# A change to a kernel

A Trainium2 kernel in Tile. Each change is traced through the code before it is run; then its result is given, and at the end why.

## The inputs

The reference program's inputs, by name, type and shape:

~~~text
L0_attn_x: float32 [4, 1024, 128]
L0_attn_W_in: float32 [128, 512]
L0_attn_conv_w: float32 [256, 4]
L0_attn_conv_b: float32 [256]
L0_attn_W_xproj: float32 [256, 40]
L0_attn_W_dt: float32 [8, 256]
L0_attn_b_dt: float32 [256]
L0_attn_A_log: float32 [256, 16]
L0_attn_D: float32 [256]
L0_attn_W_out: float32 [256, 128]
L0_ffn_wg: float32 [128, 8]
L0_ffn_w1: float32 [8, 128, 512]
L0_ffn_b1: float32 [8, 512]
L0_ffn_w2: float32 [8, 512, 128]
L0_ffn_b2: float32 [8, 128]
L1_attn_Wq: float32 [128, 128]
L1_attn_Wk: float32 [128, 128]
L1_attn_Wv: float32 [128, 128]
L1_attn_Wo: float32 [128, 128]
L1_attn_Wf1: float32 [128, 8]
L1_attn_Wf2: float32 [8, 128]
L1_attn_Wg1: float32 [128, 8]
L1_attn_Wg2: float32 [8, 128]
L1_attn_norm_weight: float32 [128]
L1_ffn_phi_w: float32 [2048, 128]
L1_ffn_phi_b: float32 [2048]
L1_ffn_expert_w: float32 [64, 128, 128]
L1_ffn_expert_b: float32 [64, 128]
~~~

## The kernel

This version passes the check below. Parts that the changes do not touch are left out, as marked.

~~~python
from contextlib import ExitStack
import concourse.bass as bass
import concourse.tile as tile
from concourse import mybir
from concourse._compat import with_exitstack
from concourse.masks import make_identity, make_upper_triangular
F32 = mybir.dt.float32
I32 = mybir.dt.int32
BF16 = mybir.dt.bfloat16
AF = mybir.ActivationFunctionType
ALU = mybir.AluOpType
AX = mybir.AxisListType
PSUM = bass.MemoryType.PSUM
DRAM = bass.MemoryType.DRAM
P = 128
B, S, D = 4, 1024, 128
T = B * S
NT = T // P
EPS = 1e-5
E, K, H, CAP = 8, 2, 512, 1024
NHC = H // P
NSLOT = E * CAP
NSB = NSLOT // P
DI, DS, DC, DR = 256, 16, 4, 8
NC = DI // P
XO = (0, 32, 64)
POOL_STATES = frozenset(n for n in range(DS) if n * 6 % DS >= 6)
NE, PS = 64, 32
NS = NE * PS
NSC = NS // P
NH, HD = 16, 8
GO = 32
ENGINES = {
# ... lines 34 to 36 left out
COLS = {}
# ... lines 38 to 48 left out
NCOLS = _n
@with_exitstack
def macaron_kernel(ctx: ExitStack, tc: tile.TileContext, a: dict, out: bass.AP):
    nc = tc.nc
    const = ctx.enter_context(tc.tile_pool(name="const", bufs=1))
    small = ctx.enter_context(tc.tile_pool(name="small", bufs=2))
    dram = ctx.enter_context(tc.tile_pool(name="dram", bufs=1, space=DRAM))
    x = const.tile([P, NT, D], F32, name="x")
# ... lines 57 to 59 left out
    def load(name, shape, pool=const, eng=nc.scalar):
        t = pool.tile(shape, F32, name=name, tag=name)
        eng.dma_start(out=t, in_=a[name])
        return t
    cols = load("cols", [P, NCOLS])
    wg = load("wg", [D, E])
    ident = const.tile([P, P], F32, name="ident")
    make_identity(nc, ident)
    eps_t = const.tile([P, 1], F32, name="eps_t")
    nc.gpsimd.memset(eps_t, EPS)
    half_t = const.tile([P, 1], F32, name="half_t")
    nc.gpsimd.memset(half_t, -0.5)
    y2_d = dram.tile([K * T + NSLOT, D], F32, name="y2_d")
    zero = const.tile([P, 512], F32, name="zero")
# ... lines 74 to 80 left out
    def ln_begin(tag):
        return (
            const.tile([P, NT, 2], F32, name=f"mv{tag}"),
            const.tile([P, NT], F32, name=f"rstd{tag}"),
            const.tile([P, NT], F32, name=f"nmr{tag}"),
        )
    def ln_stats(ln, j0, n=4):
        for j in range(j0, j0 + n):
            st = small.tile([P, 6], F32, name="st", bufs=4)
            nc.vector.bn_stats(st, x[:, j, :])
            nc.vector.bn_aggr(ln[0][:, j, :], st)
        nc.vector.tensor_scalar(
            ln[1][:, j0 : j0 + n], ln[0][:, j0 : j0 + n, 1], EPS, None, ALU.add
        )
    def ln_root(ln, j0, n=4):
        mv, rstd, nmr = ln
        js = slice(j0, j0 + n)
        nc.gpsimd.tensor_tensor(
            rstd[:, js], rstd[:, js], half_t.to_broadcast([P, n]), ALU.pow
        )
        nc.vector.scalar_tensor_tensor(
            nmr[:, js], mv[:, js, 0], -1.0, rstd[:, js], ALU.mult, ALU.mult
        )
    def ln_group(ln, j0):
        ln_stats(ln, j0)
        ln_root(ln, j0)
    def ln_apply(dst, j, ln):
        _, rstd, nmr = ln
        nc.scalar.activation(
            dst, x[:, j, :], AF.Identity, bias=nmr[:, j : j + 1], scale=rstd[:, j : j + 1]
        )
    def moe_layer(w1, w2, b2, tag, ln, after):
        xn_d = dram.tile([T, D], F32, name=f"xn_d{tag}")
        with ExitStack() as s:
            rp = s.enter_context(tc.tile_pool(name=f"route{tag}", bufs=1))
            src = rp.tile([P, NSB], I32, name="src")
            dest = rp.tile([P, NSB], I32, name="dest")
            gate = rp.tile([P, K, NT], F32, name="gate")
            with ExitStack() as s1:
                tp = s1.enter_context(tc.tile_pool(name=f"rtmp{tag}", bufs=1))
                wk = s1.enter_context(tc.tile_pool(name=f"rwork{tag}", bufs=4))
                ps = s1.enter_context(tc.tile_pool(name=f"rps{tag}", bufs=2, space=PSUM))
                ps1 = s1.enter_context(tc.tile_pool(name=f"rps1{tag}", bufs=1, space=PSUM))
                def iota(name, shape, pattern, base=0, mult=0, dtype=F32):
                    t = tp.tile(shape, dtype, name=name)
                    nc.gpsimd.iota(
                        t, pattern, base=base, channel_multiplier=mult,
                        allow_small_or_imprecise_dtypes=True,
                    )
                    return t
                tri_f = tp.tile([P, P], F32, name="tri_f")
                make_upper_triangular(nc, tri_f, val=1.0, diag=False)
                tri = tp.tile([P, P], BF16, name="tri")
                nc.gpsimd.tensor_copy(tri, tri_f)
                colp = ps1.tile([P, P], F32, name="colp")
                ones = tp.tile([P, P], BF16, name="ones")
# ... lines 137 to 142 left out
                keep = tp.tile([P, E, K * NT], F32, name="keep")
                nc.gpsimd.memset(keep, 1.0)
                nc.gpsimd.memset(keep[:, :, 0:1], 0.0)
                mask = tp.tile([P, E, 1 + K * NT], BF16, name="mask")
# ... lines 147 to 150 left out
                m = tp.tile([P, K, NT], F32, name="m")
                t1 = tp.tile([P, NT], F32, name="t1")
                end = tp.tile([P, K, NT], F32, name="end")
                sc = tp.tile([P, NT, E], F32, name="sc")
                eq = tp.tile([P, NT, E], F32, name="eq")
# ... lines 156 to 180 left out
                for j in range(0, NT, 4):
                    if j % 8 == 0:
                        lg = ps.tile([P, 8, E], F32, name="lg")
                    xn = wk.tile([P, 4, D], F32, name="xn")
                    pt = ps.tile([P, 4, P], F32, name="pt")
# ... lines 186 to 189 left out
                    xT = wk.tile([P, 4, P], F32, name="xT")
# ... lines 191 to 197 left out
                C = K * NT
                tot = ps1.tile([P, E * C], F32, name="tot")
                nc.tensor.matmul(tot, ones, mask[:, :, 0:C], start=True, stop=True)
                pre = ps1.tile([P, E * C], F32, name="pre")
                nc.tensor.matmul(pre, tri, mask[:, :, 1:], start=True, stop=True)
                pos = tp.tile([P, E * C], F32, name="pos")
# ... lines 204 to 209 left out
                slot = tp.tile([P, C], F32, name="slot")
# ... lines 211 to 214 left out
                full = tp.tile([P, C], F32, name="full")
                nc.vector.tensor_tensor(full, slot, end_f, ALU.is_ge)
                slot_i = tp.tile([P, C], I32, name="slot_i")
# ... lines 218 to 220 left out
                hl_i = tp.tile([P, 2, C], I32, name="hl_i")
                nc.vector.tensor_scalar(hl_i[:, 0, :], slot_i, P - 1, None, ALU.bitwise_and)
                nc.vector.tensor_scalar(hl_i[:, 1, :], slot_i, 7, None, ALU.logical_shift_right)
                hl = tp.tile([P, 2, C], BF16, name="hl")
                nc.vector.tensor_copy(hl, hl_i)
                inv = ps1.tile([P, 2, NSB], F32, name="inv")
                W = 8
                for c0 in range(0, C, W):
                    cs = slice(c0, c0 + W)
                    lo = wk.tile([P, W, P], BF16, name="lo")
# ... lines 231 to 235 left out
                    hi = wk.tile(hb, BF16, name="hi")
# ... lines 237 to 240 left out
                    hv = wk.tile([P, W, 2, NSB], BF16, name="hv")
# ... lines 242 to 250 left out
                none = tp.tile([P, NSB], F32, name="none")
                nc.vector.tensor_scalar(none, inv[:, 1, :], 0.0, None, ALU.is_equal)
                nc.vector.tensor_tensor(none, none, spare, ALU.mult)
                row = tp.tile([P, NSB], F32, name="row")
# ... lines 255 to 260 left out
                d = tp.tile([P, NT], F32, name="d")
                nc.gpsimd.tensor_tensor(d, m[:, 1, :], m[:, 0, :], ALU.subtract)
                nc.scalar.activation(d, d, AF.Exp)
                g1 = tp.tile([P, NT], F32, name="g1")
# ... lines 265 to 270 left out
            with ExitStack() as s1:
                gp = s1.enter_context(tc.tile_pool(name=f"gath{tag}", bufs=16))
                wk = s1.enter_context(tc.tile_pool(name=f"ework{tag}", bufs=2))
                yp = s1.enter_context(tc.tile_pool(name=f"ey{tag}", bufs=3))
                ps = s1.enter_context(tc.tile_pool(name=f"eps{tag}", bufs=2, space=PSUM))
                psh = s1.enter_context(tc.tile_pool(name=f"epsh{tag}", bufs=3, space=PSUM))
                NBLK = NSB // 4
                gs, dTs, hTs, eos = {}, {}, {}, {}
                spacer = wk.tile([P, 1], F32, name="spacer")
                def gather(c):
                    gs[c] = gp.tile([P, D], F32, name="g")
                    nc.gpsimd.indirect_dma_start(
                        out=gs[c], out_offset=None, in_=xn_d,
                        in_offset=bass.IndirectOffsetOnAxis(ap=src[:, c : c + 1], axis=0),
                    )
                def scatter(c):
                    d = nc.gpsimd.indirect_dma_start(
                        out=y2_d,
                        out_offset=bass.IndirectOffsetOnAxis(ap=dest[:, c : c + 1], axis=0),
                        in_=eos[c // 4][:, c % 4, :], in_offset=None,
                    )
                    tc.declare_no_dep(d.ins, group=f"rows{tag}", reason="rows of their own")
                    tc.add_to_no_dep_group(f"rows{tag}", d.ins)
                def turn(blk):
                    pt = ps.tile([P, 4, P], F32, name="pt")
                    for i in range(4):
                        nc.tensor.transpose(pt[:, i, :], gs.pop(blk * 4 + i), ident)
                    dTs[blk] = wk.tile([P, 4 * P], F32, name="dT")
                    nc.vector.tensor_copy(dTs[blk], pt.rearrange("p i q -> p (i q)"))
                def hidden(blk):
                    e = blk * 4 * P // CAP
                    dT = dTs.pop(blk)
                    hT = hTs[blk] = wk.tile([P, NHC, 4 * P], F32, name="hT")
                    for hc in range(NHC):
                        ph = psh.tile([P, 4 * P], F32, name="ph")
# ... lines 306 to 312 left out
                def output(blk):
                    e = blk * 4 * P // CAP
                    hT = hTs.pop(blk)
                    po = ps.tile([P, 4, D], F32, name="po")
# ... lines 317 to 322 left out
                    eos[blk] = wk.tile([P, 4, D], F32, name="eo", bufs=4)
# ... lines 324 to 326 left out
                AHEAD = 3
# ... lines 328 to 347 left out
                for j in range(0, NT, 4):
                    y = yp.tile([P, K, 4, D], F32, name="y")
# ... lines 350 to 364 left out
    def mamba_layer(ln, ln_next):
        HB = 512
        NJ = HB // P
        bc_d = dram.tile([B, 2, 2, DS, HB], F32, name="bc_d")
        with ExitStack() as s:
            wp = s.enter_context(tc.tile_pool(name="mw", bufs=1))
            xp = s.enter_context(tc.tile_pool(name="mx", bufs=2))
            bp = s.enter_context(tc.tile_pool(name="mb", bufs=2))
            tp = s.enter_context(tc.tile_pool(name="mtmp", bufs=2))
            wk = s.enter_context(tc.tile_pool(name="mwork", bufs=4))
            ps = s.enter_context(tc.tile_pool(name="mps", bufs=1, space=PSUM))
            psb = s.enter_context(tc.tile_pool(name="mpsb", bufs=1, space=PSUM))
            psa = s.enter_context(tc.tile_pool(name="mpsa", bufs=4, space=PSUM))
            psy = s.enter_context(tc.tile_pool(name="mpsy", bufs=1, space=PSUM))
            w_in = load("w_in", [D, 2 * DI], wp)
            w_x = load("w_x", [P, NC, XO[2] + DS], wp)
            w_dt = load("w_dt", [DR, DI], wp)
            w_out = load("w_out", [P, NC, D], wp)
            cw = wp.tile([P, DC, DI], F32, name="cw")
            nc.scalar.dma_start(
                out=cw.rearrange("p k c -> p (k c)"), in_=a["conv_wT"].partition_broadcast(P)
            )
            for k in range(DC):
                nc.vector.tensor_tensor(cw[:, k, :], cw[:, k, :], w_in[:, :DI], ALU.mult)
            def col(name, c):
                i = COLS[name].start + c
                return cols[:, i : i + 1]
            A = wp.tile([P, NC * DS], F32, name="A")
            nc.scalar.activation(A, cols[:, COLS["A_log"]], AF.Exp)
            nc.vector.tensor_scalar(A, A, -1.0, None, ALU.mult)
            dg = wp.tile([P, NC, P], F32, name="dg")
            for c in range(NC):
                nc.vector.tensor_scalar(dg[:, c, :], ident, col("D", c), None, ALU.mult)
            xTs = {}
            def prologue(b, h, r, ps=ps, tag="mm"):
                if h == 0:
                    xTs[b] = xp.tile([P, DC - 1 + S], F32, name="xT")
                    nc.gpsimd.memset(xTs[b][:, 0 : DC - 1], 0.0)
                r.update(b=b, h=h)
                xT = xTs[b]
                o = DC - 1 + h * HB
                xns = []
                for i in range(NJ):
                    g = b * (S // P) + h * NJ + i
                    xn = wk.tile([P, D], F32, name="xn")
                    ln_apply(xn, g, ln)
                    xns.append(xn)
                yield
                pt = ps.tile([P, NJ, P], F32, name="pt", tag=tag)
                for i in range(NJ):
                    nc.tensor.transpose(pt[:, i, :], xns[i], ident)
                yield
                nc.scalar.copy(xT[:, o : o + HB], pt.rearrange("p i q -> p (i q)"))
                yield
                zs = bp.tile([P, NC, HB], F32, name="zs")
                uc = bp.tile([P, NC, HB], F32, name="uc")
                pu = None
                for q in range(2 * NC + 1):
                    old, c = pu, q % NC
                    if q > 0:
                        if q <= NC:
                            nc.scalar.activation(
                                uc[:, q - 1, :], old, AF.Identity, bias=col("conv_b", q - 1)
                            )
                        else:
                            nc.scalar.copy(zs[:, q - 1 - NC, :], old)
                    if q < 2 * NC:
                        pu = ps.tile([P, HB], F32, name="pu", tag=tag)
                    if q < NC:
                        for k in range(DC):
                            nc.tensor.matmul(
                                pu, cw[:, k, c * P : (c + 1) * P],
# ... lines 437 to 445 left out
                nc.scalar.activation(uc, uc, AF.Silu)
                nc.scalar.activation(zs, zs, AF.Silu)
                yield
                dbc = r["dbc"] = bp.tile([XO[2] + DS, HB], F32, name="dbc")
                pp = ps.tile([P, HB], F32, name="pp", tag=tag)
                for c in range(NC):
# ... lines 452 to 454 left out
                    )
                yield
                nc.scalar.copy(dbc, pp[: XO[2] + DS, :])
                for i in range(2):
# ... lines 459 to 461 left out
                delta = bp.tile([P, HB, NC], F32, name="delta")
                du = bp.tile([P, HB, NC], F32, name="du")
                e = tp.tile([P, HB, NC], F32, name="e")
                pd = None
                for c in range(NC + 1):
                    if c > 0:
# ... lines 468 to 473 left out
                    if c < NC:
                        pd = ps.tile([P, HB], F32, name="pd", tag=tag)
# ... lines 476 to 478 left out
                        )
                    yield
                nc.scalar.activation(e, e, AF.Exp, scale=-1.0)
                w = tp.tile([P, HB, NC], F32, name="w")
                nc.scalar.activation(w, e, AF.Identity, bias=one_t)
                yield
                l = tp.tile([P, HB, NC], F32, name="l")
                nc.scalar.activation(l, w, AF.Ln)
                nc.vector.scalar_tensor_tensor(w, w, -1.0, e, ALU.add, ALU.subtract)
                yield
                nc.vector.tensor_tensor(l, l, w, ALU.subtract)
# ... lines 490 to 492 left out
                )
                r.update(zs=zs, uc=uc, delta=delta, du=du)
                yield
            one_t = wp.tile([P, 1], F32, name="one_t")
            nc.gpsimd.memset(one_t, 1.0)
            NG = 4
            carry = {}
            def fetch(r, n):
                b, h = r["b"], r["h"]
                if n % NG == 0:
                    r["C", n // NG] = wk.tile([P, NG, HB], F32, name="Cs", bufs=3)
# ... lines 504 to 507 left out
                if n in POOL_STATES:
                    r["B", n] = wk.tile([P, HB], F32, name="Bs")
# ... lines 510 to 512 left out
                else:
                    r["B", n] = psb.tile([P, HB], F32, name="pb")
# ... lines 515 to 520 left out
            def feed(r, n):
                eng = nc.gpsimd if n in POOL_STATES else nc.vector
                dBu = r["dBu", n] = wk.tile([P, HB, NC], F32, name="dBu")
                eng.tensor_tensor(
                    dBu, r["du"], r.pop(("B", n)).unsqueeze(2).to_broadcast([P, HB, NC]),
                    ALU.mult,
                )
            def decay(r, n):
                for c in range(NC):
                    dA = r["dA", n, c] = psa.tile([P, HB], F32, name="dA")
                    nc.scalar.activation(
                        dA, r["delta"][:, :, c], AF.Exp,
                        scale=A[:, c * DS + n : c * DS + n + 1],
                    )
            def scan(r, n):
                b, h = r["b"], r["h"]
                dBu = r.pop(("dBu", n))
                hst = r["h", n] = wk.tile([P, HB, NC], F32, name="hst")
                for c in range(NC):
                    nc.vector.tensor_tensor_scan(
                        hst[:, :, c], r.pop(("dA", n, c)), dBu[:, :, c],
                        0.0 if h == 0 else carry[b][:, c, n : n + 1],
                        ALU.mult, ALU.add,
                    )
            def keep(r, n):
                b = r["b"]
                if r["h"] == 0:
                    if n == 0:
                        carry[b] = xp.tile([P, NC, DS], F32, name="carry")
                    nc.scalar.copy(carry[b][:, :, n], r["h", n][:, HB - 1, :])
            def times_c(r, n):
                hc = r["hc", n] = wk.tile([P, HB, NC], F32, name="hc", bufs=3)
                Cs = r["C", n // NG][:, n % NG, :]
                nc.gpsimd.tensor_tensor(
                    hc, r.pop(("h", n)), Cs.unsqueeze(2).to_broadcast([P, HB, NC]), ALU.mult
                )
            def sums(r, n):
                if n == 0:
                    r["py"] = psy.tile([P, NC, HB], F32, name="py")
# ... lines 560 to 569 left out
            def epilogue(r):
                zs = r["zs"]
                nc.vector.tensor_tensor(zs, zs, r["py"], ALU.mult)
                yield
                po = ps.tile([P, NJ, D], F32, name="po", tag="mm")
                for i in range(NJ):
                    for c in range(NC):
                        nc.tensor.matmul(
                            po[:, i, :], zs[:, c, i * P : (i + 1) * P], w_out[:, c, :],
                            start=(c == 0), stop=(c == NC - 1),
                        )
                yield
                yield
                jj = r["b"] * (S // P) + r["h"] * NJ
                nc.vector.tensor_tensor(
                    x[:, jj : jj + NJ, :], x[:, jj : jj + NJ, :], po, ALU.add
                )
                yield
                ln_stats(ln_next, jj, NJ)
                yield
            halves = [(b, h) for b in range(B) for h in range(2)]
            rs = [{} for _ in halves]
            units = [(i, n) for i in range(len(halves)) for n in range(DS)]
            def at(f, k):
                if 0 <= k < len(units):
                    f(rs[units[k][0]], units[k][1])
            with tc.manual_schedule(engines=ENGINES):
                for _ in prologue(*halves[0], rs[0], psa, "dA"):
                    pass
                for k in range(3):
# ... lines 600 to 604 left out
                LEAD = 2
                ahead, behind = iter(()), iter(())
                for k in range(-LEAD, len(units) + 7):
                    if k % DS == DS - LEAD and (k + LEAD) // DS + 1 < len(rs):
                        i = (k + LEAD) // DS + 1
                        ahead = prologue(*halves[i], rs[i])
                    if k < 0:
                        next(ahead, None)
                        continue
                    if k > DS and k % DS == 2:
                        behind = epilogue(rs[k // DS - 1])
                    next(behind, None)
                    at(fetch, k + 3)
                    at(scan, k)
# ... lines 619 to 623 left out
                    next(ahead, None)
    MAX_B = 8.0
    MAX_N2 = 2.0
    def soft_weights(pool):
        phiN = load("phiT", [D, NS], pool)
        pbc = pool.tile([P, NSC], F32, name="pbc")
        flag = pool.tile([1, 1], I32, name="flag")
        with (
            tc.tile_pool(name="fold", bufs=2) as wk,
            tc.tile_pool(name="foldp", bufs=2, space=PSUM) as ps,
        ):
            pb = wk.tile([NSC, P], F32, name="pb", bufs=1)
            nc.scalar.dma_start(out=pb, in_=a["phib"].rearrange("(c p) -> c p", p=P))
            ones = wk.tile([P, P], F32, name="ones", bufs=1)
            nc.gpsimd.memset(ones, 1.0)
            n2 = wk.tile([P, NS // 512], F32, name="n2", bufs=1)
            for q in range(NS // 512):
                qs = slice(q * 512, (q + 1) * 512)
                sq = wk.tile([P, 512], F32, name="sq")
                nc.scalar.activation(sq, phiN[:, qs], AF.Square)
                pn = ps.tile([P, 512], F32, name="pn")
                nc.tensor.matmul(pn, ones, sq, start=True, stop=True)
                nc.vector.tensor_reduce(n2[:, q : q + 1], pn, AX.X, ALU.max)
                pr = ps.tile([P, 512], F32, name="pr")
# ... lines 648 to 652 left out
            pt = ps.tile([P, 512], F32, name="pt", tag="pn")
            nc.tensor.transpose(pt[:, :NSC], pb, ident[:NSC, :NSC])
            nc.scalar.copy(pbc, pt[:, :NSC])
            ab = wk.tile([P, 1], F32, name="ab", bufs=1)
# ... lines 657 to 660 left out
            pc = ps.tile([P, 512], F32, name="pc", tag="pr")
            nc.tensor.matmul(pc[:, 0:1], ones, ab, start=True, stop=True)
            nm = wk.tile([P, 1], F32, name="nm", bufs=1)
# ... lines 664 to 668 left out
            pb_d = dram.tile([1, NS], F32, name="pb_d")
# ... lines 670 to 672 left out
    def expert_weights(pool):
        ew = load("ew", [D, NE, D], pool)
        eb = pool.tile([P, NSC, D], F32, name="eb")
        for g in range(4):
            nc.scalar.dma_start(
                out=eb[g * PS : (g + 1) * PS, :, :].rearrange("p c d -> p (c d)"),
                in_=a["eb"][g].partition_broadcast(PS),
            )
        return ew, eb
    def group_sum(pool):
        smod = pool.tile([P, 4, PS], F32, name="smod")
        sm0 = pool.tile([P, PS], F32, name="sm0")
        nc.vector.tensor_reduce(
            sm0, ident.rearrange("p (g s) -> p s g", s=PS), AX.X, ALU.add
        )
        nc.vector.tensor_copy(smod, sm0.unsqueeze(1).to_broadcast([P, 4, PS]))
        return smod
    def soft_bounded(phiN, phiM, pbc, ew, eb, tag, ln, after=None, last=False):
        TB = 512
        HS = NS // 2
        NG = HS // PS
        NK = 2 * NT
        NQ = NS // 512
        CS = NSC // 2
        NB = T // TB
        out_v = out.rearrange("b (j p) d -> p (b j) d", p=P)
        with ExitStack() as s:
            sp = s.enter_context(tc.tile_pool(name=f"soft{tag}", bufs=1))
            xnp = s.enter_context(tc.tile_pool(name=f"sxn{tag}", bufs=3))
            ep = s.enter_context(tc.tile_pool(name=f"sep{tag}", bufs=3))
            dp = s.enter_context(tc.tile_pool(name=f"sdp{tag}", bufs=4))
            lp = s.enter_context(tc.tile_pool(name=f"slp{tag}", bufs=15))
            wk = s.enter_context(tc.tile_pool(name=f"swk{tag}", bufs=4))
            psl = s.enter_context(tc.tile_pool(name=f"spl{tag}", bufs=2, space=PSUM))
            psm = s.enter_context(tc.tile_pool(name=f"spm{tag}", bufs=4, space=PSUM))
            xT = sp.tile([P, T], F32, name="xT")
            nc.gpsimd.memset(xT[96:P, :], 1.0)
            yt = sp.tile([P, NSC, D], F32, name="yt")
            nmh = sp.tile([P, NT, 2], F32, name="nmh")
            nm = sp.tile([P, NT], F32, name="nm")
            nm_d = dram.tile([1, T], F32, name=f"nm_d{tag}")
            smod = group_sum(sp)
            xns, pts, ls, exs, sms, dms, px = {}, {}, {}, {}, {}, {}, {}
            def norm(j):
                g, i = divmod(j, 4)
                if i == 0:
                    xns[g] = xnp.tile([P, 4, D], F32, name="xn")
                ln_apply(xns[g][:, i, :], j, ln)
            def turn(g):
                pts[g] = psl.tile([P, HS], F32, name="pt", tag="l")
                for i in range(4):
                    nc.tensor.transpose(
                        pts[g][:, i * P : (i + 1) * P], xns[g][:, i, :], ident
                    )
            def take(g):
                nc.scalar.copy(
                    xT[: D - 1, g * TB : (g + 1) * TB], pts.pop(g)[: D - 1, :TB]
                )
            def logits(k):
                j, hf = divmod(k, 2)
                l = ls[k] = psl.tile([P, HS], F32, name="l", tag="l")
                for q in range(2):
                    o = hf * HS + q * 512
                    nc.tensor.matmul(
                        l[:, q * 512 : (q + 1) * 512], xT[:, j * P : (j + 1) * P],
                        phiN[:, o : o + 512], start=True, stop=True,
                    )
                nc.vector.tensor_reduce(nmh[:, j, hf : hf + 1], l, AX.X, ALU.min)
            def expo(k):
                j, hf = divmod(k, 2)
                exs[k] = ep.tile([P, NG, PS], F32, name="ex", tag="e")
                nc.scalar.activation(
                    exs[k].rearrange("p n s -> p (n s)"), ls.pop(k), AF.Exp,
                    bias=nmh[:, j, hf : hf + 1], scale=-1.0,
                )
            def total(k):
                sm = sms[k] = wk.tile([P, NG], F32, name="sm")
                nc.vector.tensor_reduce(sm, exs[k], AX.X, ALU.add)
                nc.vector.reciprocal(sm, sm)
            def weigh(k):
                dms[k] = dp.tile([P, NG, PS], F32, name="dm", tag="d")
                nc.gpsimd.tensor_tensor(
                    dms[k], exs.pop(k), sms.pop(k).unsqueeze(2).to_broadcast([P, NG, PS]),
                    ALU.mult,
                )
            def spread(k):
                j, hf = divmod(k, 2)
                dmf = dms.pop(k).rearrange("p n s -> p (n s)")
                for q in range(2):
                    if j == 0:
                        px[hf * 2 + q] = psm.tile([P, 512], F32, name="px", tag="m")
                    nc.tensor.matmul(
                        px[hf * 2 + q], xns[j // 4][:, j % 4, :],
                        dmf[:, q * 512 : (q + 1) * 512],
                        start=(j == 0), stop=(j == NT - 1),
                    )
            def maxima(j0, n):
                js = slice(j0, j0 + n)
                nc.vector.tensor_reduce(nm[:, js], nmh[:, js, :], AX.X, ALU.min)
                pt = psl.tile([P, HS], F32, name="pt", tag="l")
                nc.tensor.transpose(pt[:n, :P], nm[:, js], ident)
                mr = wk.tile([NT, P], F32, name="mr", bufs=2)
                nc.scalar.copy(mr[:n, :], pt[:n, :P])
                ts = slice(j0 * P, (j0 + n) * P)
                nc.sync.dma_start(
                    out=nm_d[:, ts].rearrange("o (j p) -> (o j) p", p=P), in_=mr[:n, :]
                )
                nc.sync.dma_start(out=xT[D - 1 : D, ts], in_=nm_d[:, ts])
            mids = [{} for _ in range(NQ)]
            def mid_a(q):
                r = mids[q]
                xs = ep.tile([P, 4, P], F32, name="xs", tag="e")
# ... lines 785 to 788 left out
                pt = r["pt"] = psm.tile([P, 4, P], F32, name="pt", tag="m")
                for i in range(4):
                    nc.tensor.transpose(pt[:, i, :], xs[:, i, :], ident)
                mv = wk.tile([P, 4, 2], F32, name="smv")
                for i in range(4):
                    st = small.tile([P, 6], F32, name="st", bufs=4)
                    nc.vector.bn_stats(st, pt[:, i, :])
                    nc.vector.bn_aggr(mv[:, i, :], st)
                rs = r["rs"] = wk.tile([P, 4], F32, name="srs")
                nc.vector.tensor_scalar(rs, mv[:, :, 1], EPS, None, ALU.add)
                nc.gpsimd.tensor_tensor(rs, rs, half_t.to_broadcast([P, 4]), ALU.pow)
                nr = r["nr"] = wk.tile([P, 4], F32, name="snr")
                nc.vector.scalar_tensor_tensor(nr, mv[:, :, 0], -1.0, rs, ALU.mult, ALU.mult)
            def mid_b(q):
                r = mids[q]
                th = dp.tile([P, 4, P], F32, name="th", tag="d")
# ... lines 805 to 809 left out
                pt = psm.tile([P, 4, P], F32, name="pt", tag="m")
                for i in range(4):
                    nc.tensor.transpose(pt[:, i, :], th[:, i, :], ident)
                r["xq"] = dp.tile([P, 4 * P], F32, name="xq", tag="d")
                nc.vector.tensor_copy(r["xq"], pt.rearrange("p i q -> p (i q)"))
            def mid_c(q):
                c = q * 4
                pe = psm.tile([P, 4, D], F32, name="pe", tag="m")
# ... lines 818 to 828 left out
            def clogits(u):
                t, c = divmod(u, CS)
                pl = pls[u] = psl.tile([P, 2, TB], F32, name="pl", tag="l")
                for i in range(2):
                    nc.tensor.matmul(
                        pl[:, i, :], phiM[:, (2 * c + i) * P : (2 * c + i + 1) * P],
                        xT[:, t * TB : (t + 1) * TB], start=True, stop=True,
                    )
            def cexpo(u):
                t, c = divmod(u, CS)
                pl = pls.pop(u)
                L = Ls[u] = lp.tile([P, 2, TB], F32, name="L")
# ... lines 841 to 845 left out
                if c == 1:
                    accs[t] = ep.tile([P, 2, TB], F32, name="acc", tag="e")
# ... lines 848 to 850 left out
                if c == CS - 1:
                    acc = accs[t]
                    accs[t] = dp.tile([P, TB], F32, name="acc1", tag="d")
                    nc.gpsimd.tensor_tensor(accs[t], acc[:, 0, :], acc[:, 1, :], ALU.add)
            def denom(t):
                pd = psm.tile([P, TB], F32, name="pd", tag="m")
                nc.tensor.matmul(
                    pd, smod.rearrange("p g s -> p (g s)"), accs.pop(t), start=True, stop=True
                )
                rds[t] = psm.tile([P, TB], F32, name="rd", tag="m")
                nc.vector.reciprocal(rds[t], pd)
            def cweigh(u):
                t = u // CS
                nc.vector.tensor_tensor(
                    Ls[u], Ls[u], rds[t].unsqueeze(1).to_broadcast([P, 2, TB]), ALU.mult
                )
            def mix(u):
                t, c = divmod(u, CS)
                if c == 0:
                    pys[t] = psm.tile([P, TB], F32, name="py", tag="m")
                L = Ls.pop(u)
# ... lines 872 to 876 left out
                if c == CS - 1:
                    yTs[t] = dp.tile([P, TB], F32, name="yT", tag="d")
                    nc.scalar.copy(yTs[t], pys.pop(t))
            def finish(t):
                po = psm.tile([P, 4, P], F32, name="po", tag="m")
                yT = yTs.pop(t)
                for i in range(4):
                    nc.tensor.transpose(po[:, i, :], yT[:, i * P : (i + 1) * P], ident)
                x4 = x[:, t * 4 : t * 4 + 4, :]
                nc.vector.scalar_tensor_tensor(x4, po, 0.5, x4, ALU.mult, ALU.add)
                if after:
                    after(t * 4)
                if last:
                    nc.sync.dma_start(out=out_v[:, t * 4 : t * 4 + 4, :], in_=x4)
            LAG = 3
            SEAM = 3
            WL, XL = 10, 12
# ... lines 894 to 936 left out
    def soft_layer(phiT, ew, eb, tag, ln, after=None, last=False):
        with ExitStack() as s:
            sp = s.enter_context(tc.tile_pool(name=f"soft{tag}", bufs=1))
            xT = sp.tile([P, T], F32, name="xT")
            nc.gpsimd.memset(xT[96:P, :], 1.0)
            yt = sp.tile([P, NSC, D], F32, name="yt")
            mp = sp.tile([P, NT, PS], F32, name="mp")
            smod = group_sum(sp)
            with ExitStack() as s1:
                mid = s1.enter_context(tc.tile_pool(name=f"smid{tag}", bufs=1))
                xs = mid.tile([P, NS], F32, name="xs")
                with ExitStack() as s2:
                    d1 = s2.enter_context(tc.tile_pool(name=f"sd{tag}", bufs=3))
                    xnp = s2.enter_context(tc.tile_pool(name=f"sxn{tag}", bufs=3))
                    psx = s2.enter_context(
                        tc.tile_pool(name=f"spsx{tag}", bufs=1, space=PSUM)
                    )
                    ps = s2.enter_context(
                        tc.tile_pool(name=f"sps{tag}", bufs=2, space=PSUM)
                    )
                    px = psx.tile([P, NS], F32, name="px")
                    HS = NS // 2
                    NG = HS // PS
                    bc = [P, NG, PS]
                    for j0 in range(0, NT, 4):
                        xn = xnp.tile([P, 4, D], F32, name="xn")
                        pt = ps.tile([P, HS], F32, name="pt", tag="l")
# ... lines 964 to 972 left out
                        for i in range(4):
                            j = j0 + i
                            mh = d1.tile([P, 2, PS], F32, name="mh")
                            for hf in range(2):
                                l = ps.tile([P, HS], F32, name="l", tag="l")
# ... lines 978 to 985 left out
                                mx = d1.tile([P, NG], F32, name="mx")
                                nc.vector.tensor_reduce(mx, l3, AX.X, ALU.max)
                                ex = d1.tile([P, NG, PS], F32, name="ex")
# ... lines 989 to 995 left out
                                tr = d1.tile([P, NG, PS // 2], F32, name="tr")
# ... lines 997 to 1002 left out
                                sm = d1.tile([P, NG], F32, name="sm")
                                nc.vector.tensor_reduce(sm, tr[:, :, :w], AX.X, ALU.add)
                                nc.vector.reciprocal(sm, sm)
                                dm = d1.tile([P, NG, PS], F32, name="dm")
# ... lines 1007 to 1025 left out
                ps = s1.enter_context(tc.tile_pool(name=f"smps{tag}", bufs=2, space=PSUM))
                xt = mid.tile([P, NSC, D], F32, name="xt")
                smv = mid.tile([P, NSC, 2], F32, name="smv")
                for c in range(0, NSC, 4):
                    pt = ps.tile([P, 4, P], F32, name="pt")
# ... lines 1031 to 1035 left out
                    for i in range(4):
                        st = small.tile([P, 6], F32, name="st", bufs=4)
                        nc.vector.bn_stats(st, xt[:, c + i, :])
                        nc.vector.bn_aggr(smv[:, c + i, :], st)
                srs = mid.tile([P, NSC], F32, name="srs")
                nc.scalar.activation(srs, smv[:, :, 1], AF.Sqrt, bias=eps_t)
                nc.vector.reciprocal(srs, srs)
                for c in range(0, NSC, 4):
                    pt = ps.tile([P, 4, P], F32, name="pt")
# ... lines 1045 to 1053 left out
                    xq = mid.tile([P, 4 * P], F32, name="xq", bufs=2)
                    nc.vector.tensor_copy(xq, pt.rearrange("p i q -> p (i q)"))
                    pe = ps.tile([P, 4, D], F32, name="pe")
# ... lines 1057 to 1066 left out
            with ExitStack() as s1:
                lp = s1.enter_context(tc.tile_pool(name=f"sl{tag}", bufs=2))
                wk = s1.enter_context(tc.tile_pool(name=f"swk{tag}", bufs=2))
                psl = s1.enter_context(tc.tile_pool(name=f"spl{tag}", bufs=2, space=PSUM))
                psm = s1.enter_context(tc.tile_pool(name=f"spm{tag}", bufs=2, space=PSUM))
                psy = s1.enter_context(tc.tile_pool(name=f"spy{tag}", bufs=2, space=PSUM))
                TB = 512
                out_v = out.rearrange("b (j p) d -> p (b j) d", p=P)
                def logits(t):
                    ts = slice(t * TB, (t + 1) * TB)
                    mr = wk.tile([P, 4, 4, PS], F32, name="mr")
# ... lines 1078 to 1080 left out
                    pm = psm.tile([P, TB], F32, name="pm", tag="m")
# ... lines 1082 to 1087 left out
                    mb = wk.tile([P, TB], F32, name="mb")
                    nc.scalar.copy(mb, pm)
                    L = lp.tile([P, NSC, TB], F32, name="L")
                    acc = wk.tile([P, 2, TB], F32, name="acc")
                    for c in range(0, NSC, 2):
                        pl = psl.tile([P, 2, TB], F32, name="pl")
# ... lines 1094 to 1108 left out
                def mix(t, L, acc):
                    pd = psm.tile([P, TB], F32, name="pd", tag="m")
# ... lines 1111 to 1115 left out
                    rd = psm.tile([P, TB], F32, name="rd", tag="m")
                    nc.vector.reciprocal(rd, pd)
                    py = psy.tile([P, TB], F32, name="py")
# ... lines 1119 to 1128 left out
                    yT = wk.tile([P, TB], F32, name="yT")
                    nc.scalar.copy(yT, py)
                    po = psy.tile([P, 4, P], F32, name="po", tag="py")
# ... lines 1132 to 1146 left out
    def gla_layer(ln, ln_next):
        with ExitStack() as s:
            wp = s.enter_context(tc.tile_pool(name="gw", bufs=1))
            bp = s.enter_context(tc.tile_pool(name="gb", bufs=2))
            wk = s.enter_context(tc.tile_pool(name="gwork", bufs=2))
            ps = s.enter_context(tc.tile_pool(name="gps", bufs=2, space=PSUM))
            psv = s.enter_context(tc.tile_pool(name="gpsv", bufs=2, space=PSUM))
            pso = s.enter_context(tc.tile_pool(name="gpso", bufs=2, space=PSUM))
# ... lines 1155 to 1158 left out
            blk = wp.tile([P, NH, HD], F32, name="blk")
# ... lines 1160 to 1168 left out
            sel = wp.tile([P, 2, 2, NH], F32, name="sel")
# ... lines 1170 to 1172 left out
            bsrc = wp.tile([P, 2, HD // 2, 2, NH], F32, name="bsrc")
# ... lines 1174 to 1179 left out
            spread_w = wp.tile([P, 2, P], F32, name="spread_w")
            ph = ps.tile([P, 4, P], F32, name="ph", tag="mm")
# ... lines 1182 to 1186 left out
            hsel = wp.tile([P, 32], F32, name="hsel")
# ... lines 1188 to 1191 left out
            hq = wp.tile([P, 4, 4, 32], F32, name="hq")
            nc.gpsimd.memset(hq, 0.0)
            hback = wp.tile([P, 4, P], F32, name="hback")
            ph = ps.tile([P, 4, P], F32, name="ph", tag="mm")
# ... lines 1196 to 1202 left out
            HB = 512
            NJ = HB // P
            NV = 2
            steps = [(p, i) for p in range(2) for i in range(0, HD // 2, NV)]
            halves = [(b, h) for b in range(B) for h in range(2)]
            NU = len(steps)
            rs = [{} for _ in halves]
            sts, qss, pvs = {}, {}, {}
            def prologue(u):
                r = rs[u]
                j0 = u * NJ
                pt = ps.tile([P, NJ, P], F32, name="pt", tag="mm")
                for i in range(NJ):
                    g = j0 + i
                    xn = wk.tile([P, D], F32, name="xn", bufs=4)
                    ln_apply(xn, g, ln)
                    nc.tensor.transpose(pt[:, i, :], xn, ident)
                xT = bp.tile([P, HB], F32, name="xT")
                nc.scalar.copy(xT, pt.rearrange("p i q -> p (i q)"))
                yield
                qkv = r["qkv"] = bp.tile([P, 3, HB], F32, name="qkv")
                for i in range(2):
                    pq = ps.tile([P, HB], F32, name="pq", tag="mm")
                    nc.tensor.matmul(pq, wqkv[:, i, :], xT, start=True, stop=True)
                    nc.scalar.activation(qkv[:, i, :], pq, AF.Silu)
                yield
                pq = ps.tile([P, HB], F32, name="pq", tag="mm")
                nc.tensor.matmul(pq, wqkv[:, 2, :], xT, start=True, stop=True)
                nc.scalar.copy(qkv[:, 2, :], pq)
                p1 = ps.tile([P, HB], F32, name="p1", tag="mm")
                nc.tensor.matmul(p1[: GO + HD, :], wfg1, xT, start=True, stop=True)
                lr = bp.tile([GO + HD, HB], F32, name="lr")
                nc.scalar.copy(lr, p1[: GO + HD, :])
                yield
                fg = r["fg"] = bp.tile([P, 2, HB], F32, name="fg", bufs=3)
                for i, o in enumerate((0, GO)):
                    p2 = ps.tile([P, HB], F32, name="p2", tag="mm")
                    nc.tensor.matmul(
                        p2, wfg2[o : o + HD, :], lr[o : o + HD, :], start=True, stop=True
                    )
                    nc.scalar.activation(fg[:, i, :], p2, AF.Sigmoid)
                yield
            def spread(k):
                p, i0 = steps[k % NU]
                pvs[k] = psv.tile([P, NV, HB], F32, name="pv")
                for i in range(NV):
                    qd = slice((i0 + i) * 32, (i0 + i + 1) * 32)
                    nc.tensor.matmul(
                        pvs[k][:, i, :], spread_w[qd, p, :], rs[k // NU]["qkv"][qd, 2, :],
                        start=True, stop=True,
                    )
            def times_k(k):
                nc.vector.tensor_tensor(
                    pvs[k], pvs[k],
                    rs[k // NU]["qkv"][:, 1, :].unsqueeze(1).to_broadcast([P, NV, HB]),
                    ALU.mult,
                )
            def scan(k):
                r = rs[k // NU]
                kv = pvs.pop(k)
                st = sts[k] = wk.tile([P, NV, HB], F32, name="st", bufs=NU + 2)
                for i in range(NV):
                    nc.vector.tensor_tensor_scan(
                        st[:, i, :], r["fg"][:, 0, :], kv[:, i, :],
                        0.0 if halves[k // NU][1] == 0 else sts[k - NU][:, i, HB - 1 : HB],
                        ALU.mult, ALU.add,
                    )
            def times_q(k):
                qss[k] = wk.tile([P, NV, HB], F32, name="qs", bufs=3)
                nc.gpsimd.tensor_tensor(
                    qss[k], sts[k],
                    rs[k // NU]["qkv"][:, 0, :].unsqueeze(1).to_broadcast([P, NV, HB]),
                    ALU.mult,
                )
            def sums(k):
                r = rs[k // NU]
                p, i0 = steps[k % NU]
                if k % NU == 0:
                    r["po"] = pso.tile([P, HB], F32, name="po")
                qs = qss.pop(k)
                for i in range(NV):
                    nc.tensor.matmul(
                        r["po"][(i0 + i) * 32 : (i0 + i + 1) * 32, :],
                        sel[:, p, :, :].rearrange("e r h -> e (r h)"), qs[:, i, :],
                        start=(p == 0), stop=(p == 1),
                    )
            def epilogue(u):
                r = rs[u]
                og = wk.tile([P, HB], F32, name="og")
# ... lines 1292 to 1294 left out
                sq = wk.tile([P, HB], F32, name="sq")
                nc.scalar.activation(sq, og, AF.Square)
                pm = ps.tile([P, P], F32, name="pm", tag="mm")
# ... lines 1298 to 1302 left out
                rn = wk.tile([P, P], F32, name="rn")
# ... lines 1304 to 1306 left out
                pr = ps.tile([P, HB], F32, name="pr", tag="mm")
# ... lines 1308 to 1313 left out
                py = ps.tile([P, NJ, D], F32, name="py", tag="mm")
# ... lines 1315 to 1324 left out
            NK = NU * len(halves)
# ... lines 1326 to 1347 left out
    def moe(tag, ln, after):
        with ExitStack() as s:
            wpool = s.enter_context(tc.tile_pool(name=f"moew{tag}", bufs=1))
            w1 = load("w1", [D, E, H], wpool, nc.sync)
            w2 = load("w2", [P, E, NHC, D], wpool, nc.sync)
            b2 = wpool.tile([P, E, D], F32, name="b2")
            nc.sync.dma_start(
                out=b2.rearrange("p e d -> p (e d)"), in_=a["b2"].partition_broadcast(P)
            )
            moe_layer(w1, w2, b2, tag, ln, after)
# ... lines 1358 to 1361 left out
    spool = ctx.enter_context(tc.tile_pool(name="softw", bufs=1, side="right"))
    phiN, pbc, flag = soft_weights(spool)
    mamba_layer(lns[1], lns[2])
    spool2 = ctx.enter_context(tc.tile_pool(name="softw2", bufs=1, side="right"))
# ... lines 1366 to 1369 left out
    def rest(soft):
        soft("a", lns[3], lambda j: ln_group(lns[4], j))
        gla_layer(lns[4], lns[5])
        for j in range(0, NT, 16):
            ln_root(lns[5], j, 16)
        soft("b", lns[5], last=True)
    bounded = nc.values_load(flag, min_val=0, max_val=1)
    with tc.If(bounded > 0) as cmp:
        with tc.tile_pool(name="softm", bufs=1) as pool:
            phiM = pool.tile([D, NS], F32, name="phiM")
            nc.scalar.copy(phiM, phiN)
            mone = pool.tile([1, 512], F32, name="mone")
# ... lines 1382 to 1390 left out
def kernel(**inputs):
# ... lines 1392 to 1396 left out
    def per_partition(v):
        v = v.reshape((-1, P) + v.shape[1:])
        return np.moveaxis(v, 1, 0).reshape(P, -1)
    def vh(v, axis=0):
        v = np.moveaxis(v, axis, 0)
        v = v.reshape((NH, HD) + v.shape[1:]).swapaxes(0, 1).reshape(v.shape)
        return np.moveaxis(v, 0, axis)
# ... lines 1404 to 1443 left out
    args = {
        n[3:]: nc.dram_tensor(
# ... lines 1446 to 1449 left out
    out = nc.dram_tensor("out", (B, S, D), F32, kind="ExternalOutput").ap()
# ... lines 1451 to 1455 left out
~~~

## The check

Each version is built for the chip and then run in the instruction-level simulator with its race detector on. The run must end, and the outputs must be finite and agree with the reference within bounds. A version can fail by a data race, a semaphore race, a deadlock, NaN or inf, wrong values, a read of memory that it has not written, or a refusal by the build. The simulator fills memory that was never written with NaN and refuses most reads of bytes that still belong to an earlier tile. Tile gives a tile its slot at its first write; tiles of one tag take their slots in the order in which the code first writes them, while other ready work may be reordered; a deadlock over slots is found when the kernel is built. The race detector takes semaphore waits and drains, with what follows from them, as order. Queue order serves between TensorE's matmuls and transposes, except in the row-tile case below; on another engine it does not order a compute instruction's write after an earlier compute instruction's read, whatever the distance. It also counts as data races, when nothing orders them, two engines on one PSUM bank and 32-partition quadrant, reads included; two matmuls from different row tiles of one tiling mode into one bank and quadrant; and two Pool instructions in which different Q7 cores both read or both write the same 16 partitions, the cores being counted from each operand's start partition. A wait on an engine's compute instruction covers its earlier compute instructions. Most reads of SBUF or PSUM bytes last written under another tensor's name are refused, padding included.

## Change 1, to the kernel above

~~~diff
--- before.py
+++ after.py
@@ -395,13 +395,12 @@
             dg = wp.tile([P, NC, P], F32, name="dg")
             for c in range(NC):
                 nc.vector.tensor_scalar(dg[:, c, :], ident, col("D", c), None, ALU.mult)
-            xTs = {}
+            xTs = [wp.tile([P, DC - 1 + S], F32, name=f"xT{i}") for i in range(2)]
+            for t in xTs:
+                nc.gpsimd.memset(t[:, 0 : DC - 1], 0.0)
             def prologue(b, h, r, ps=ps, tag="mm"):
-                if h == 0:
-                    xTs[b] = xp.tile([P, DC - 1 + S], F32, name="xT")
-                    nc.gpsimd.memset(xTs[b][:, 0 : DC - 1], 0.0)
                 r.update(b=b, h=h)
-                xT = xTs[b]
+                xT = xTs[b % 2]
                 o = DC - 1 + h * HB
                 xns = []
                 for i in range(NJ):
@@ -409,6 +408,7 @@
                     xn = wk.tile([P, D], F32, name="xn")
                     ln_apply(xn, g, ln)
                     xns.append(xn)
+                yield
                 yield
                 pt = ps.tile([P, NJ, P], F32, name="pt", tag=tag)
                 for i in range(NJ):
@@ -459,6 +459,7 @@
                     nc.sync.dma_start(
                         out=bc_d[b, h, i], in_=dbc[XO[1 + i] : XO[1 + i] + DS, :]
                     )
+                yield
                 delta = bp.tile([P, HB, NC], F32, name="delta")
                 du = bp.tile([P, HB, NC], F32, name="du")
                 e = tp.tile([P, HB, NC], F32, name="e")
@@ -484,9 +485,10 @@
                 yield
                 l = tp.tile([P, HB, NC], F32, name="l")
                 nc.scalar.activation(l, w, AF.Ln)
+                yield
                 nc.vector.scalar_tensor_tensor(w, w, -1.0, e, ALU.add, ALU.subtract)
-                yield
                 nc.vector.tensor_tensor(l, l, w, ALU.subtract)
+                yield
                 nc.vector.tensor_tensor(delta, delta, l, ALU.add)
                 nc.vector.tensor_tensor(
                     du, delta, uc.rearrange("p c t -> p t c"), ALU.mult
@@ -571,6 +573,7 @@
                 zs = r["zs"]
                 nc.vector.tensor_tensor(zs, zs, r["py"], ALU.mult)
                 yield
+                yield
                 po = ps.tile([P, NJ, D], F32, name="po", tag="mm")
                 for i in range(NJ):
                     for c in range(NC):
@@ -578,7 +581,6 @@
                             po[:, i, :], zs[:, c, i * P : (i + 1) * P], w_out[:, c, :],
                             start=(c == 0), stop=(c == NC - 1),
                         )
-                yield
                 yield
                 jj = r["b"] * (S // P) + r["h"] * NJ
                 nc.vector.tensor_tensor(
@@ -602,12 +604,12 @@
                 at(feed, 1)
                 at(decay, 0)
                 at(decay, 1)
-                LEAD = 2
-                ahead, behind = iter(()), iter(())
+                LEAD = 5
+                ahead, old, behind = (iter(()) for _ in range(3))
                 for k in range(-LEAD, len(units) + 7):
                     if k % DS == DS - LEAD and (k + LEAD) // DS + 1 < len(rs):
                         i = (k + LEAD) // DS + 1
-                        ahead = prologue(*halves[i], rs[i])
+                        old, ahead = ahead, prologue(*halves[i], rs[i])
                     if k < 0:
                         next(ahead, None)
                         continue
@@ -621,6 +623,7 @@
                     at(times_c, k - 1)
                     at(feed, k + 2)
                     at(sums, k - 2)
+                    next(old, None)
                     next(ahead, None)
     MAX_B = 8.0
     MAX_N2 = 2.0
~~~

### Trace

1. The diff in order.
 - `xTs` becomes two `wp` tiles `xT0`, `xT1`, with columns 0..2 zeroed once; `prologue` picks `xTs[b % 2]`. The per-sample `xp` tile and its memset go.
 - One `yield` is added after the `xn` loop and one after the `bc_d` DMAs.
 - Around `l`, Ln, the `w` update and `l - w` are respaced, for one more `yield` net.
 - In `epilogue`, a second `yield` comes before `po` (tag `mm`, which reads `zs`), and one after `po` goes.
 - `LEAD` goes from 2 to 5; a generator `old` keeps the displaced prologue running, with `next(old, None)` before `next(ahead, None)`.

2. xT. Is any column read that nobody wrote? The memset covers 0..2. The copy writes `xT[:, o : o + HB]` with o = 3 or 515, so columns 3..1026 are filled and 0..2 are never overwritten. With DC = 4 the convolution is meant to reach back three columns; its exact slice is partly left out. Sample 2 rewrites `xT0` after sample 0's matmuls have read it. It is one tile, so Tile orders that write after the earlier reads. Two slots of 1027 floats in `xp` become two tiles of that size in `wp`, so space is unchanged. The memset is legal on GpSimd because the tile is SBUF.

3. Names. `for t in xTs` binds `t` in `mamba_layer`, and the inner `old, c = pu, q % NC` is local to `prologue`. The outer `old` is initialised by the three-way unpack. No capture goes wrong here.

4. Step count. Lines 437 to 445 are left out, so the yields Y of the q loop must be bounded. In the passing version the other printed yields put `r.update(... du=du)` in step 11 + Y: ln, transposes, copy, the q loop, silu, pp, three in the c loop, `w`, `l`, then the update. Old LEAD 2 starts half 1 at k = -2, so k + 3 steps are done at the end of trip k. `at(feed, k + 2)` for unit 16 comes at k = 14 and reads `r["du"]`, with 16 steps done. Hence Y is at most 5, which is one yield for each of q = 0..4.

5. Is `du` still ready in time? The new count is 19. With LEAD 5 half 1 starts at k = -5, and k + 6 steps are done after trip k, which is 19 at k = 13. Feed of unit 16 at k = 14 finds it. For half 2, which starts at k = 11, half 1's prologue has had 16 steps by the end of k = 10; `old` then gives it steps 17, 18, 19 at k = 11, 12, 13. The last half starts at k = 91. At k = 107, i = 8 fails `< len(rs)`, so `ahead` simply runs out. The lookup chain holds.

6. bc_d. The DMAs sit in step 12, at k = 6 for half 1, and fetch of unit 16 is at k = 13. They precede it in code, and Tile tracks the DRAM tile.

7. `zs` has tag `zs` in `bp`, bufs=2. Half i therefore takes half i-2's slot at its first write. Is that write still behind the last read of the old one? The first write is `nc.scalar.copy(zs[:, q - 1 - NC, :], old)` at q = 3.
 - Before: steps 1 to 3 are ln, transposes and copy, and q = 0..3 are steps 4..7. Half 2 started at k = 14, so step 7 came at k = 20. `epilogue(rs[0])` is created at k = 18: the multiply at 18, the `po` matmuls at 19. The last read of half 0's `zs` was written one trip before the reuse.
 - After: the extra ln yield makes q = 3 step 8. Half 2 starts at k = 11, so step 8 comes at k = 18. The epilogue multiplies at 18, does nothing at 19, and issues the `po` matmuls at 20.
 So the third `zs` is written at k = 18, two trips before the last reader of the first.

8. Could Tile resolve that by letting the `po` matmuls run earlier? They need a slot of tag `mm` in `ps`, whose bufs=1 means one bank.
 - In trip 18 at q = 3, the copy into `zs` reads `old`, the `pu` of q = 2, in that only slot. The same trip then makes the `pu` of q = 3 for the second z matmul.
 - That `pu` cannot take the slot until the q = 2 `pu` is released, which needs the `zs` copy.
 - The `zs` copy needs a `zs` slot. Half 0 and half 1 hold both; half 1's epilogue is created only at k = 34, so only half 0's can come free.
 - Half 0's `zs` is released after all its accessors, including `nc.tensor.matmul(po[:, i, :], zs[:, c, ...], ...)` at k = 20.
 - That `po` is first written after the `pu` of q = 3 in the `mm` tag, since tiles of a tag are first written in code order.
 The chain closes: `zs` copy, then `po` of half 0, then `pu` of q = 3, then the `zs` copy again. Reordering across engines does not cut it, since each link is a slot or data dependency; the left-out `ENGINES` does not matter.

9. Does the hidden yield placement rescue it? The new write must come at step 10 or later to fall at the end of k = 20, past `po`. That needs all five allowed yields before q = 3, none after q = 3 or q = 4. A yield at the loop's level gives three, hence step 8. Fewer yields make the write earlier still and only tighten the cycle.

10. Other tags. `uc` is first written at q = 1, step 6, k = 16 for half 2. Sums of half 0's unit 15 falls at k = 17, and whether it reads `uc` is in the left-out part of `sums`. `po` at 20 and `pp` at the end of 21 would have shared the bank in order, the add being early in 21. `xn` has four slots and its transposes are long past. `e`, `w` and `l` have two slots each, and the overlap covers only `ahead` steps 1 to 3, so nothing else is pressed.

11. Weighing. The xT change and the step arithmetic hold. The `zs` reuse forms a slot cycle at half 2, certain on every schedule that keeps tag order, and it is met when the kernel is built. The doubt left is the unseen yields in the q loop. The forecast is a deadlock over slots.

Verdict before the run: it deadlocks (chance of passing: 6 in 100).

### Result

The version deadlocked.

~~~text
DeadlockException: Deadlock detected!
Tile zs_2514 (needed by I-2581, InstTensorCopy from kernel.py::430) is waiting for a slot of tag 'zs' (without tag= or offset=, a tile's tag is its name) of pool 'mb' (bufs=2); all of that tag's slots are held by zs_2106, zs_2189.
Tile pu_2582 (needed by I-2583, InstMatmult from kernel.py::441) is waiting for a slot of tag 'mm' of pool 'mps' (bufs=1); all of that tag's slots are held by pu_2560.
Tile Bs_2737 (needed by I-2738, InstDMACopy from kernel.py::512) is waiting for a slot of tag 'Bs' (without tag= or offset=, a tile's tag is its name) of pool 'mwork' (bufs=4); all of that tag's slots are held by Bs_2609, Bs_2661, Bs_2679, Bs_2720.
Tile hc_2638 (needed by I-2639, InstTensorTensor from kernel.py::556) is waiting for a slot of tag 'hc' (without tag= or offset=, a tile's tag is its name) of pool 'mwork' (bufs=3); all of that tag's slots are held by hc_2572, hc_2593, hc_2618.
If the tiles on a line above must be live at the same time, raise bufs= for their tag or give some of them another tag.
  line 1454, in kernel: with tile.TileContext(nc) as tc:
~~~

## Trying a fix

Steps 7 and 8 found it: `zs_2514`, wanted by the copy at line 430, finds both slots held by `zs_2106` and `zs_2189`, while `pu_2582` waits for the `mm` slot of `pu_2560`. A third `zs` slot breaks the chain and keeps both `LEAD = 5` and the respaced `epilogue`.

~~~diff
--- before.py
+++ after.py
@@ -417,5 +417,5 @@
                 nc.scalar.copy(xT[:, o : o + HB], pt.rearrange("p i q -> p (i q)"))
                 yield
-                zs = bp.tile([P, NC, HB], F32, name="zs")
+                zs = bp.tile([P, NC, HB], F32, name="zs", bufs=3)
                 uc = bp.tile([P, NC, HB], F32, name="uc")
                 pu = None
~~~

Half 2's `zs` takes a free slot at k = 18. Half 3 writes its own at k = 34, after half 0's `po` matmuls at k = 20, and later halves repeat this. `uc` had already got past its third tile when the build stopped. The cost is 4 KiB per partition; the printed tiles come to roughly 190 KiB of 208. Left are space in unseen lines and a hidden conflict on `mm` around k = 20 and 21. Chance of passing: 86 in 100.

The patched version passed the check.

The run confirms that a third `zs` slot ends the deadlock and that the pools still fit; the patched version was not run on a chip. It cures the fault and keeps `LEAD = 5` and every respaced `yield`, giving up 4 KiB per partition. The "roughly 190 KiB" rests partly on left-out lines, and the run prints no total. Writing the `epilogue` product to a tile of its own would likely also do, since that multiply comes earlier in trip 18.

## Why change 1 failed

The rule comes from the check: a tile takes its slot at its first write, and tiles of one tag are first written in code order. A slot's next first write must therefore not wait, even through another tag, on a reader that itself stands behind that write. Before the change, step 7's count put the `po` matmuls one trip ahead of the reuse, and that order protected the two slots.

On a chip. The build stops while the instructions are being ordered, so no program exists and nothing reaches a chip.

The trace in hindsight. The forecast was right, and by the real cause. Steps 7 and 8 decided it, and both hold. Step 4 inferred the left-out yields of the q loop, and step 9 showed that fewer would only tighten the cycle; the result agrees but does not print the count. Step 10 left open whether `sums` reads `uc`; the message names no `uc` tile, and the patched version keeps `uc` at bufs=2.

To carry over. When a prologue is started earlier or an epilogue's reader is delayed, count for each rotating tag the trip of the new first write against the trip of the old tile's last reader, and check whether that reader itself waits, for data, for a slot of any tag or in the engine order that `tc.manual_schedule` fixes, behind the new write.
